# A change to a kernel

A Trainium2 kernel in raw Bass. Each change is traced through the code before it is run; then its result is given, and at the end why.

## The inputs

From the reference program:

~~~python
kernel_name = 'mk_adaln_ffn_d2_seqx_r4_9e93fd'
~~~

The reference program's inputs, by name, type and shape:

~~~text
x: float32 [32, 64, 1024]
cond_128: float32 [32, 128]
fside_S_0: float32 [64]
L0_cond_W0: float32 [128, 128]
L0_cond_b0: float32 [128]
L0_cond_W1: float32 [128, 128]
L0_cond_b1: float32 [128]
L0_cond_W2: float32 [128, 8]
L0_cond_b2: float32 [8]
L0_cond_weight: float32 [8, 64, 64, 1]
L0_cond_bias_k: float32 [8, 64]
L0_ffn_gate: float32 [8, 16]
L0_ffn_kernel: float32 [1024, 1024]
L0_ffn_bias: float32 [1024]
L0_ffn_lora_A: float32 [16, 32, 1024]
L0_ffn_lora_B: float32 [16, 1024, 32]
L0_ffn_lora_A_shared: float32 [32, 1024]
L0_ffn_lora_B_shared: float32 [1024, 32]
L1_cond_weight: float32 [64, 16, 9]
L1_cond_c_weight: float32 [64, 128]
L1_ffn_w12: float32 [2048, 1024]
L1_ffn_b12: float32 [2048]
L1_ffn_w3: float32 [1024, 1024]
L1_ffn_b3: float32 [1024]
~~~

## The kernel

This version passes the check below. Parts that the changes do not touch are left out, as marked.

~~~python
import numpy as np
import concourse.bass as bass
from concourse import mybir
from contextlib import ExitStack
F32 = mybir.dt.float32
F32R = mybir.dt.float32r
ALU = mybir.AluOpType
ACT = mybir.ActivationFunctionType
AX = mybir.AxisListType
P = 128
NB, NC, NL = 32, 64, 1024
ROWS = NB * NC
TILES = ROWS // P
KT = NL // P
HALF = 512
NE, ND = 8, 128
NG, ROWS_G = 8, ROWS // 8
TG = ROWS_G // P
NLORA, RANK = 16, 32
OC = 4
NPART = NC // OC
OCT, R8 = 4, 8
PH, BLK = 8, NL // 8
CG, GRP, TAPS = 16, 4, 9
PAD = TAPS // 2
RB = ROWS // HALF
NJ = NL // P
def layered_kernel(nc, x, cond, fside, c0_w0, c0_b0, c0_w1, c0_b1, c0_w2, c0_b2, c0_weight, c0_bias_k,
                   f0_gate, f0_kernel, f0_bias, lora_a, lora_b, lora_a_s, lora_b_s,
                   c1_weight, c1_c_weight, w12, b12, w3, b3, out):
    ds = bass.ds
    x_rows = x.rearrange("b c l -> (b c) l")
# ... lines 33 to 37 left out
    bias_dram = nc.dram_tensor("bias_scratch", [2, ROWS], F32).ap()
    ctx = ExitStack()
    with ctx:
        BASE = -(-nc.sbuf_base // 64) * 64
        def at(name, shape, kb, dt=F32):
            return nc.alloc_sbuf_tensor_at(name, shape, dt, offset=BASE + int(kb * 1024))
        def sem(name):
            return ctx.enter_context(nc.semaphore(name))
        wk_hi = at("wk_hi", [P, KT, NL], 0, F32R)
        wk_lo = at("wk_lo", [P, KT, NL], 32, F32R)
        NA = (NG + 1) * RANK
        la_hi = at("la_hi", [P, KT, NA], 64, F32R)
        la_lo = at("la_lo", [P, KT, NA], 73, F32R)
        la_g = [at(f"la_g{s}", [P, KT, P], 82 + 4 * s, F32R) for s in range(2)]
        z_2 = [at(f"z_2{s}", [P, ROWS_G], 94 + s, F32R) for s in range(2)]
        y_hi = [at(f"y_hi{s}", [P, TG, KT, P], 96 + 16 * s, F32R) for s in range(2)]
        y_lo = [at(f"y_lo{s}", [P, TG, KT, P], 104 + 16 * s, F32R) for s in range(2)]
        x_in = [at(f"x_in{s}", [P, NL], 128 + 4 * s) for s in range(4)]
# ... lines 56 to 63 left out
        lb_1 = [at(f"lb_1{s}", [P, NL], 158.25 + 4 * s, F32R) for s in range(2)]
        lb_2 = [at(f"lb_2{s}", [P, NL], 182.25 + 4 * s, F32R) for s in range(2)]
        y_bias = at("y_bias", [P, ROWS], 166.25)
        mix = at("mix", [P, TILES, P], 174.25)
        c_bias = at("c_bias", [P, ROWS], 182.25)
        taps = at("taps", [P, GRP, 2, P], 190.25)
        f_bias = at("f_bias", [P, NL], 194.25)
        ident = at("ident", [P, P], 198.25)
        b12_s = at("b12_s", [P, 2, NJ], 198.75)
        b1_j = at("b1_j", [P, 1], 198.875)
        gate_e = at("gate_e", [P, NG, R8], 199)
# ... lines 75 to 81 stand in the diff
        wpad = at("wpad", [NC, 24, CG], 136)
        w9_raw = at("w9_raw", [NC, CG, TAPS], 137.5)
        cw_raw = at("cw_raw", [NC, ND], 138.25)
# ... lines 85 to 90 stand in the diff
            k = next(small)
            for _ in range(-(-4 * int(np.prod(shape[1:])) // 32) - 1):
# ... lines 93 to 95 left out
        emb_s, emb_t = tiny("emb_s", [NB, ND]), tiny("emb_t", [ND, NB])
        cw_t, biask_s = tiny("cw_t", [ND, NC]), tiny("biask_s", [P, NC])
        fside_s = tiny("fside_s", [NB, NC])
        yb_c, cb_c = tiny("yb_c", [NB, NC]), tiny("cb_c", [NB, NC])
        h1_s, h2_s = tiny("h1_s", [P, NB]), tiny("h2_s", [P, NB])
        gate_c, warm = tiny("gate_c", [P, NG]), tiny("warm", [P, 1])
        m_r = [tiny(f"m{n}", [P, n]) for n in (64, 32, 16, 8)]
# ... lines 103 to 123 left out
        ps = ctx.enter_context(nc.psum_tensor("ps", [P, 8 * HALF], F32))
        def bank(n, k=1):
            return ps[:, n * HALF:(n + k) * HALF]
        cond_in = sem("cond_in")
        mlp_in = sem("mlp_in")
        biask_in = sem("biask_in")
        small_in = sem("small_in")
        gate_in, la_in, las_in = sem("gate_in"), sem("la_in"), sem("las_in")
        expert_in, fbias_in, b12_in = sem("expert_in"), sem("fbias_in"), sem("b12_in")
        raw_in = [sem(f"raw_in{s}") for s in range(4)]
        raw_free = sem("raw_free")
        w_in = [sem(f"w_in{s}") for s in range(2)]
        w_free = sem("w_free")
        x_loaded = [sem(f"x_loaded{s}") for s in range(4)]
        lb_loaded = [sem(f"lb_loaded{s}") for s in range(2)]
        consts_made = sem("consts_made")
        mix_zeroed, wpad_zeroed = sem("mix_zeroed"), sem("wpad_zeroed")
        setup_chain = sem("setup_chain")
# ... lines 142 to 144 left out
        lg_mm, nmax_made, exp_made = sem("lg_mm"), sem("nmax_made"), sem("exp_made")
        att_made, att_mm, att_taken = sem("att_made"), sem("att_mm"), sem("att_taken")
# ... lines 147 to 153 stand in the diff
        las_mm, las_hi_made, las_lo_made = sem("las_mm"), sem("las_hi_made"), sem("las_lo_made")
        gate_made = sem("gate_made")
        lbs_turned, lbs_made = sem("lbs_turned"), sem("lbs_made")
        lb_hi_made = sem("lb_hi_made")
        lora_mm = sem("lora_mm")
        lora_taken = sem("lora_taken")
        la_hi_made = sem("la_hi_made")
        lbs_stored, lb_stored = sem("lbs_stored"), [sem(f"lb_stored{n}") for n in range(2)]
        wk_hi_made, wk_lo_made, wk_lo_pool = sem("wk_hi_made"), sem("wk_lo_made"), sem("wk_lo_pool")
        lb_in = [sem(f"lb_in{c}") for c in range(4)]
        lb_turned = sem("lb_turned")
# ... lines 165 to 167 left out
        y_hi_made, y_lo_made = sem("y_hi_made"), sem("y_lo_made")
        z_mm, z_hi_made, z_taken = sem("z_mm"), sem("z_hi_made"), sem("z_taken")
# ... lines 170 to 191 left out
        res_made = sem("res_made")
        o_mm = sem("o_mm")
# ... lines 194 to 209 stand in the diff
        def mix_result(a):
            v = ps[a * NC:(a + 1) * NC, 4 * HALF:].rearrange("p (o c t a) -> p a t c o", o=4 * OC, c=4, a=2)
            return v[:, a]
        def lb_result(n):
            return bank(LB_BANKS[n]).rearrange("p (c q b) -> p c q b", c=2, q=PH)
        def lb_part(hl, n):
            return (lb_c[hl][:, n % 2, :].rearrange("p (c b q) -> p c q b", c=4, q=PH)
                    [:, 2 * (n // 2):2 * (n // 2) + 2])
        block = ctx.enter_context(nc.Block())
        @block.sync
        def _(sp):
            def load_raw(n, src, rows=P):
                if n >= 4:
                    wait_slot(sp, n - 4)
                sp.dma_start(raw[n % 4][0:rows, :], src).then_inc(raw_in[n % 4], 16)
            sp.dma_start(emb_s[:, :], cond).then_inc(cond_in, 16)
            sp.dma_start(w1_s[:, :], c0_w1).then_inc(mlp_in, 16)
            sp.dma_start(w2_s[:, :], c0_w2).then_inc(mlp_in, 16)
# ... lines 228 to 274 stand in the diff
                for hl in range(2):
                    for odd in range(2):
                        sp.dma_start(lb_w[hl, odd, pair], lb_c[hl][64 * odd:64 * odd + 64, pair, :]).then_inc(lb_stored[pair], 16)
            x8_rows = x8_dram.rearrange("k c (t n) e -> n t c k e", n=2 * GRP)
            def store_x1(t, s, made):
                sp.wait_ge(x1_made, made)
                sp.wait_ge(pads_made, 4)
                sp.dma_start(x1_dram[ds(t * P, P), :], slots(x1_t[s])).then_inc(x1_stored[s], 16)
                for n in range(2 * GRP):
                    sp.dma_start(x8_rows[n, ds(t, 1)].rearrange("a c k e -> (a c) k e"),
                                 slots(x1_t[s])[n * CG:(n + 1) * CG, :].rearrange("p (k e) -> p k e", e=BLK + 1)
                                 ).then_inc(x1_stored[s], 16)
            def load_lb(s, src, top):
                for n in range(2):
                    sp.dma_start(lb_1[s][top + n * RANK:top + (n + 1) * RANK, :].bitcast(F32),
                                 src[0:RANK, :]).then_inc(lb_loaded[s], 16)
# ... lines 291 to 298 stand in the diff
            sp.wait_ge(lb_stored[1], 64)
            load_lb(0, group_lb(0), 0)
            sp.wait_ge(y_mm, 4)
            sp.wait_ge(xb_made, 2)
            for t in (4, 5):
                load_x(t, t - 4)
            load_lb(1, group_lb(NG), 2 * RANK)
            load_lb(1, group_lb(1), 0)
            def rows_of_x1(i, first=False):
# ... lines 308 to 325 left out
            def load_w(s, src):
                for q in range(4):
                    dst = raw[s][32 * q:32 * q + 32, :].rearrange("b (m l) -> b m l", m=4)
# ... lines 329 to 340 left out
            def load_x8(cb, s):
                for part in range(2):
                    k0 = (part * 4 + PAD) % PH
# ... lines 344 to 419 left out
        def _(pool):
            pool.memset(ident[:, :], 0.0).then_inc(consts_made, 1)
            pool.wait_ge(consts_made, 1)
            pool.affine_select(out=ident[:, :], in_=ident[:, :], compare_op=ALU.not_equal, fill=1.0,
                               base=0, pattern=[[-1, P]], channel_multiplier=1).then_inc(consts_made, 1)
            pool.memset(sel[:, :], 0.0).then_inc(consts_made, 1)
            pool.wait_ge(consts_made, 3)
# ... lines 427 to 446 stand in the diff
            pool.wait_ge(las_lo_made, 1)
            for s in range(2):
                for src, c0 in ((la_hi, 2 * RANK), (la_lo, 3 * RANK)):
                    pool.tensor_copy(la_g[s][:, :, c0:c0 + RANK], src[:, :, NG * RANK:].bitcast(F32))
                gather_la(s, s)
            fb_v = f_bias[:, :].rearrange("p (b h q) -> p h q b", h=2, q=4)
# ... lines 453 to 460 stand in the diff
                pads = x1_t[s][:, :, :].rearrange("p h e -> p (h e)")
                pool.memset(pads[:, 0:HB].rearrange("p (q b) -> p q b", b=BLK + 1)[:, :, BLK:], 0.0).then_inc(pads_made, 1)
                pool.memset(pads[:, HB:2 * HB].rearrange("p (q b) -> p q b", b=BLK + 1)[:, :, 0:1], 0.0).then_inc(pads_made, 1)
            for t in range(2):
                pool.wait_ge(x_loaded[t], 16)
                x_plus_bias(t, t)
            with pool.Fori(0, 3) as i:
                for k in range(4):
# ... lines 469 to 473 left out
                    pool.wait_ge(x_loaded[(k + 2) % 4], i * 16 + (16 if k < 2 else 32))
                    x_plus_bias((k + 2) % 4, k % 2)
            for t in range(TILES - 4, TILES - 2):
                pool.wait_ge(x1_stored[t % 2], 144 * (t // 2 + 1))
                pool.wait_ge(x_loaded[(t + 2) % 4], 16 * ((t + 2) // 4 + 1))
                x_plus_bias((t + 2) % 4, t % 2)
            pool.wait_ge(b3_in, 16)
            def residual(s, loaded, free):
                pool.wait_ge(x1_loaded[s], loaded)
                if free is not None:
                    pool.wait_ge(out_stored[s], free)
                pool.tensor_tensor(res[s][:, :].rearrange("p (b h q) -> p h q b", h=2, q=4), blocks(x1_in[s]),
                                   b3_s[:, :].rearrange("p (b h q) -> p h q b", h=2, q=4), ALU.add).then_inc(res_made, 1)
# ... lines 487 to 492 left out
        def _(act):
            act.sem_inc(c_taken, 8)
            act.sem_inc(silu_made, 1)
            act.dma_start(w0_s[:, :], c0_w0).then_inc(cond_in, 16)
            with nc.allow_non_contiguous_dma(reason="a few columns of small arrays"):
# ... lines 498 to 503 stand in the diff
                act.wait_ge(lora_mm, n + 1)
                act.activation(la_hi[:, 2 * n:2 * n + 2, 0:NG * RANK],
                               bank(LA_BANKS[n]).rearrange("p (a c) -> p a c", a=2), ACT.Copy).then_inc(la_hi_made, 1)
# ... lines 507 to 510 left out
            act.wait_ge(h2_mm, 1)
            act.activation(h2_s[:, :], bank(0)[:, 96:128], ACT.Gelu, bias=b1_s[:, :]).then_inc(h2_act, 1)
# ... lines 513 to 557 stand in the diff
            for k in range(2, 4):
                split_y(TILES - 4 + k, 1, k % 2)
            def w12_hi_part(j, s, first=False):
                for half in range(2):
                    act.wait_ge(turned, j * 2 + half + 1)
                    if half == 0 and not first:
                        act.wait_ge(g2_mm, j * 4)
                    act.activation(w12_hi[s][:, half, :, :].rearrange("p q m -> p (q m)"), w_t[half][:, :],
                                   ACT.Copy).then_inc(w_hi_made, 1)
            w12_hi_part(0, 0, True)
            with act.Fori(0, 4) as i:
                for k in range(8):
                    act.wait_ge(c_taken, i * 8 + k + 9)
                    act.activation(c_hi[:, ds(i, 1), :, k * NC:(k + 1) * NC].rearrange("p a q (g o) -> p (a q) g o", g=GRP),
                                   c_f[k % 4][:, :].rearrange("p (g q o) -> p q g o", g=GRP, q=PH),
                                   ACT.Copy).then_inc(c_hi_made, 1)
# ... lines 574 to 621 left out
        def _(dve):
            steps = [0]
            def link(ins):
                steps[0] += 1
                ins.then_inc(setup_chain, 1)
                dve.wait_ge(setup_chain, steps[0])
# ... lines 628 to 631 left out
            dve.wait_ge(consts_made, 2)
            for n, m in enumerate(m_r):
                src, w = (m_r[n - 1] if n else ident), m.shape[1]
                link(dve.tensor_tensor(m[:, :], src[:, 0:w], src[:, w:2 * w], ALU.add))
            dve.wait_ge(cond_t, 1)
            dve.tensor_copy(emb_t[:, :], bank(0)[:, 0:NB]).then_inc(emb_taken, 1)
            dve.wait_ge(gate_mm, 1)
            dve.tensor_copy(gate_c[:, :], bank(1)[:, 0:NG]).then_inc(gate_taken, 1)
            dve.wait_ge(gate_taken, 1)
            dve.tensor_tensor(gate_e[:, :, :], gate_c[:, :].unsqueeze(2).to_broadcast([P, NG, R8]),
                              m_r[-1][:, :].unsqueeze(1).to_broadcast([P, NG, R8]), ALU.mult).then_inc(gate_made, 1)
            def la_lo_part(n):
                dve.wait_ge(la_hi_made, n + 1)
                dve.tensor_tensor(la_lo[:, 2 * n:2 * n + 2, 0:NG * RANK], bank(LA_BANKS[n]).rearrange("p (a c) -> p a c", a=2),
# ... lines 646 to 653 stand in the diff
            dve.reduce_max(nmax[:, :], lg[:, :], AX.X, negate=True).then_inc(nmax_made, 1)
            dve.wait_ge(exp_made, 1)
            link(dve.reciprocal(rsum[:, :], esum[:, :]))
            dve.tensor_scalar(att[:, :, :], ex[:, :].unsqueeze(2).to_broadcast([NB, NE, NPART]), rsum[:, :], None,
                              ALU.mult).then_inc(att_made, 1)
            dve.wait_ge(att_mm, 1)
# ... lines 660 to 665 stand in the diff
                dve.wait_ge(part_mm, q + 1)
                dve.tensor_copy(mix_t[:, OC * q:OC * (q + 1), :, :],
                                bank(4 + q)[:, 0:OC * NC].rearrange("p (o i) -> p o i", o=OC).unsqueeze(2)
                                .to_broadcast([P, OC, 2, NC])).then_inc(part_taken, 1)
# ... lines 670 to 686 stand in the diff
                        dve.wait_ge(y_lo_made, t * 2 + h - 1)
# ... lines 688 to 698 stand in the diff
                    dve.wait_ge(u_mm, g * 2 + 2)
                z = bank(6)[:, 0:ROWS_G]
                dve.tensor_copy(z_1[s][:, :], z).then_inc(z_hi_made, 1)
                dve.wait_ge(z_hi_made, g + 1)
                for top in (0, 2 * RANK):
                    a, b = slice(top, top + RANK), slice(top + RANK, top + 2 * RANK)
                    dve.tensor_tensor(z_2[s][a, :], z[a, :], z_1[s][a, :], ALU.subtract)
                    last = dve.tensor_copy(z_2[s][b, :], z_1[s][a, :])
                last.then_inc(z_taken, 1)
            def take_x1(t, s):
                dve.wait_ge(u_mm, t + 5)
# ... lines 710 to 742 stand in the diff
            take_x1(1, 1)
            take_z(1, 1, True)
            def take_group(i, k):
                t, g = i * 4 + 2 * k, i * 2 + k
                take_y(t + 2, 1 - k, 0)
                take_x1(t, 0)
                take_y(t + 3, 1 - k, 1)
                take_x1(t + 1, 1)
                take_z(g + 1, 1 - k)
            dve.wait_ge(bias_rest_loaded, 16)
# ... lines 753 to 877 left out
        def _(pe):
# ... lines 879 to 881 left out
            def mm(o, l, r, start, stop):
                return pe.matmul(o, l, r, start=start, stop=stop)
            def products(o, l_hi, l_lo, r_hi, r_lo, first, last):
                for n, (l, r) in enumerate(((l_hi, r_hi), (l_hi, r_lo), (l_lo, r_hi))):
                    for dst, src in zip(o, r):
                        ins = mm(dst, l, src, first and n == 0, last and n == 2)
                return ins
            def la_result(n):
                dst = bank(LA_BANKS[n])
                for a in range(2):
                    cols = dst[:, a * ROWS_G:(a + 1) * ROWS_G].rearrange("p (g k r) -> p k g r", k=OCT, r=R8)
                    for k in range(OCT):
                        c0 = (2 * n + a) * P
                        last = mm(cols[:, k], la_raw[:, k, c0:c0 + P], gate_e[:, :, :].rearrange("p g r -> p (g r)"),
                                  True, True)
                last.then_inc(lora_mm, 1)
            pe.wait_ge(consts_made, 2)
            pe.wait_ge(cond_in, 48)
            pe.transpose(bank(0)[:, 0:NB], emb_s[:, :], ident[0:NB, 0:NB]).then_inc(cond_t, 1)
            pe.wait_ge(emb_taken, 1)
            mm(bank(0)[:, 64:96], w0_s[:, :], emb_t[:, :], True, True).then_inc(h1_mm, 1)
            pe.wait_ge(consts_made, 4)
            pe.wait_ge(gate_in, 16)
            mm(bank(1)[:, 0:NG], sel[:, :], gate_t[:, :], True, True).then_inc(gate_mm, 1)
            pe.wait_ge(mlp_in, 64)
            pe.wait_ge(h1_act, 1)
            mm(bank(0)[:, 96:128], w1_s[:, :], h1_s[:, :], True, True).then_inc(h2_mm, 1)
            pe.wait_ge(h2_act, 1)
            mm(bank(0)[0:NB, 128:136], h2_s[:, :], w2_s[:, :], True, True).then_inc(lg_mm, 1)
            pe.wait_ge(att_made, 1)
            pe.transpose(bank(0)[:, 160:160 + NB], att[:, :, :].rearrange("b e c -> b (e c)"), ident[0:NB, 0:NB]).then_inc(att_mm, 1)
# ... lines 913 to 918 stand in the diff
                   True, True).then_inc(part_mm, 1)
            for q in range(4):
                pe.wait_ge(part_taken, q + 1)
                for o in range(OC):
# ... lines 923 to 956 stand in the diff
                    if not first:
                        pe.wait_ge(y_taken, t * 2 + h - 1)
                    for k in range(4):
                        c0 = (4 * h + k) * P
                        last = mm(bank(h)[:, k * P:(k + 1) * P], x_in[slot][:, c0:c0 + P],
                                  mix[:, ds(t, 1), :].rearrange("p a r -> p (a r)"), True, True)
                    last.then_inc(y_mm, 1)
            def z_group(g, s, first=False):
                pe.wait_ge(la_gathered, g + 1)
                pe.wait_ge(y_lo_made, g * 4 + 4)
                if not first:
                    pe.wait_ge(z_taken, g)
                dst = bank(6)[:, 0:ROWS_G]
                for k in range(KT):
# ... lines 971 to 989 stand in the diff
            def u_lora(dst, t, s, a, g):
                pe.wait_ge(z_taken, g + 1)
                rows = slice(a * P, (a + 1) * P)
                for z, b in ((z_1, lb_1), (z_2, lb_2)):
# ... lines 994 to 1015 stand in the diff
            u_lora(dst1, 1, 0, 1, 0)
            pe.wait_ge(lora_taken, N_LORA)
            z_group(1, 1)
            def group(i, k):
                t, g = i * 4 + 2 * k, i * 2 + k
                y_tile(t + 2, (2 * k + 2) % 4, i * 16 + (16 if k == 0 else 32))
                u_lora(u_tile(t, k, 0, i * LB_NEXT + LB_FIRST), t, k, 0, g)
                y_tile(t + 3, (2 * k + 3) % 4, i * 16 + (16 if k == 0 else 32))
                u_lora(u_tile(t + 1, k, 1, None), t + 1, k, 1, g)
                z_group(g + 1, 1 - k)
# ... lines 1026 to 1036 left out
            def convolve(i, first=False):
                for k in range(8):
# ... lines 1039 to 1043 left out
                    for g in range(GRP):
                        src, dst = x8[k // 4][:, (k % 4) * GRP + g, :], bank(k)[:, g * P:(g + 1) * P]
                        mm(dst, src[:, 0:BLK], taps[:, g, 0, :], True, False)
                        last = mm(dst, src[:, 1:BLK + 1], taps[:, g, 1, :], False, True)
# ... lines 1048 to 1052 left out
            def gate_step(j, s, first=False):
                pe.wait_ge(w_lo_made, j * 2 + 2)
                for rb in range(RB):
# ... lines 1056 to 1059 left out
                    for half, done in ((0, g1_mm), (1, g2_mm)):
                        for q in range(PH):
                            last = products([bank(2 * rb + half)], w12_hi[s][:, half, q, :], w12_lo[s][:, half, q, :],
# ... lines 1063 to 1102 left out
~~~

## The check

Each version is built for the chip and then run in the instruction-level simulator with its race detector on. The run must end, and the outputs must be finite and agree with the reference within bounds. A version can fail by a data race, a semaphore race, a deadlock, NaN or inf, wrong values, a read of memory that it has not written, or a refusal by the build. The simulator fills memory that was never written with NaN and refuses most reads of bytes that still belong to an earlier tile.

## Change 1, to the kernel above

~~~diff
--- before.py
+++ after.py
@@ -75,7 +75,7 @@
         raw = [at(f"raw{s}", [P, NL], k) for s, k in enumerate((199.75, 203.75, 90, 140))]
         expert = at("expert", [P, OC * NC], 152.25)
         att_s = at("att_s", [P, 4, 4, NB], 153.25)
-        la_raw = at("la_raw", [P, OCT, NL], 112)
+        la_raw = at("la_raw", [P, OCT, NL], 48)
         lb_t = at("lb_t", [P, OCT, 4, PH, 32], 112)
         mix_t = at("mix_t", [P, 4 * OC, 2, NC], 144.25)
         lb_c = [at("lb_c_lo", [P, 2, NL], 182.25), at("lb_c_hi", [P, 2, NL], 158.25)][::-1]
@@ -85,6 +85,7 @@
         lbs_t = at("lbs_t", [RANK, NL], 186.25)
         lbs_c = [at("lbs_hi", [RANK, NL], 158.25), at("lbs_lo", [RANK, NL], 162.25)]
         sel = at("sel", [NLORA, P], 190.25)
+        yb_r, ones = at("yb_r", [P, HALF], 155.25), at("ones", [P, P], 157.25)
         las_raw = at("las_raw", [RANK, NL], 186.25)
         small = iter(range(int(182.25 * 32), int(186.25 * 32)))
         def tiny(name, shape):
@@ -147,7 +148,8 @@
         part_mm, part_taken = sem("part_mm"), sem("part_taken")
         mix_mm, mix_made = sem("mix_mm"), sem("mix_made")
         bias_mm, bias_made = sem("bias_mm"), sem("bias_made")
-        yb_stored, cb_stored, bias_loaded = sem("yb_stored"), sem("cb_stored"), sem("bias_loaded")
+        yb_spread, yb_mm, yb_made = sem("yb_spread"), sem("yb_mm"), sem("yb_made")
+        yb_stored, cb_stored = sem("yb_stored"), sem("cb_stored")
         bias_rest_loaded = sem("bias_rest_loaded")
         c_bias_loaded = [sem(f"c_bias_loaded{s}") for s in range(2)]
         wpad_made, taps_mm, taps_made = sem("wpad_made"), sem("taps_mm"), sem("taps_made")
@@ -194,16 +196,16 @@
         out_made = sem("out_made")
         out_stored = [sem(f"out_stored{s}") for s in range(2)]
         N_LORA = 8
-        LA_BANKS, LB_BANKS = (4, 5, 6, 7), (4, 5, 7, 6)
-        RAW_LBS, RAW_LB = KT, KT + 1
-        POOL_WK = (1, 2)
-        def uses_of_dve(n):
-            return sum(k not in POOL_WK for k in range(n))
+        LA_BANKS, LB_BANKS = (4, 5, 6, 7), (7, 6, 7, 6)
+        RAW_LBS, RAW_LB = 4, KT + 1
+        POOL_WK = (0, 1, 2)
+        def raw_of(k):
+            return k if k < RAW_LBS else k + 1
         def wait_slot(eng, n):
             if n in POOL_WK:
-                eng.wait_ge(wk_lo_pool, POOL_WK.index(n) + 1)
+                eng.wait_ge(wk_lo_pool, n + 1)
             else:
-                eng.wait_ge(raw_free, uses_of_dve(n + 1))
+                eng.wait_ge(raw_free, n + 1 - len(POOL_WK))
         lb_raw = [at(f"lb_raw{s}", [P, NL], 144.25 + 4 * s) for s in range(2)] + [raw[(RAW_LB + c) % 4] for c in range(2)]
         LB_FIRST, LB_NEXT = 96, 48
         W12_USES = 2 * NJ
@@ -228,47 +230,48 @@
             sp.dma_start(expert[:, :], c0_weight.rearrange("k (c o) i a -> (k c) (o i a)", o=OC)).then_inc(expert_in, 16)
             with nc.allow_non_contiguous_dma(reason="a gate of 8 x 16"):
                 sp.dma_start(gate_t[:, :], f0_gate.rearrange("g n -> n g")).then_inc(gate_in, 16)
+            def load_wk(k):
+                load_raw(raw_of(k), f0_kernel[k * P:(k + 1) * P, :])
+            def load_x(t, k):
+                sp.dma_start(x_in[k][:, :], x_rows[ds(t * P, P), :]).then_inc(x_loaded[k], 16)
+            load_wk(0)
+            load_x(0, 0)
             la_v = lora_a.rearrange("n (k r) i -> k n r i", k=OCT)
             for k in range(OCT):
                 sp.dma_start(la_raw[:, k, :], la_v[k]).then_inc(la_in, 16)
-            for t in range(2):
-                sp.dma_start(x_in[t][:, :], x_rows[t * P:(t + 1) * P, :]).then_inc(x_loaded[t], 16)
+            load_wk(1)
+            load_x(1, 1)
+            load_wk(2)
+            load_wk(3)
             def store_bias(n, src, stored):
                 sp.wait_ge(bias_made, n + 1)
                 sp.dma_start(bias_dram[n].rearrange("(b o) -> b o", o=NC), src[:, :]).then_inc(stored, 16)
             store_bias(0, yb_c, yb_stored)
-            load_raw(0, f0_kernel[0:P, :])
-            load_raw(1, f0_kernel[P:2 * P, :])
-            sp.wait_ge(yb_stored, 16)
-            def load_y_bias(r0, r1, loaded):
-                sp.dma_start(y_bias[:, r0:r1], bias_dram[0, r0:r1].partition_broadcast(P)).then_inc(loaded, 16)
-            load_y_bias(0, HALF, bias_loaded)
-            for k in range(2, 4):
-                load_raw(k, f0_kernel[k * P:(k + 1) * P, :])
-            load_y_bias(HALF, ROWS, bias_rest_loaded)
-            store_bias(1, cb_c, cb_stored)
-            load_raw(4, f0_kernel[4 * P:5 * P, :])
             lb_v = lora_b.rearrange("(a n) (c b q) r -> c a b n (q r)", n=4, c=4, b=32)
             def load_lora_b(c):
                 for a in range(4):
                     sp.dma_start(lb_raw[c][32 * a:32 * a + 32, :].rearrange("b (n e) -> b n e", n=4),
                                  lb_v[c, a]).then_inc(lb_in[c], 16)
+            load_raw(RAW_LBS, lora_b_s.rearrange("(b o) r -> b (o r)", b=32), rows=32)
             sp.wait_ge(mix_mm, 4)
             load_lora_b(0)
             load_lora_b(1)
+            load_wk(4)
+            store_bias(1, cb_c, cb_stored)
             for k in range(5, KT):
-                load_raw(k, f0_kernel[k * P:(k + 1) * P, :])
-            sp.wait_ge(taps_mm, 1)
-            sp.dma_start(x_in[2][:, :], x_rows[2 * P:3 * P, :]).then_inc(x_loaded[2], 16)
-            load_raw(RAW_LBS, lora_b_s.rearrange("(b o) r -> b (o r)", b=32), rows=32)
+                load_wk(k)
             for c in (2, 3):
                 wait_slot(sp, RAW_LB + c - 2 - 4)
                 load_lora_b(c)
+            sp.wait_ge(taps_mm, 1)
+            load_x(2, 2)
             sp.wait_ge(lbs_made, 2)
             for hl in range(2):
                 sp.dma_start(lb_dram[NG, hl], lbs_c[hl][:, :]).then_inc(lbs_stored, 16)
-            wait_slot(sp, KT - 1)
-            sp.dma_start(x_in[3][:, :], x_rows[3 * P:4 * P, :]).then_inc(x_loaded[3], 16)
+            wait_slot(sp, raw_of(KT - 2))
+            load_x(3, 3)
+            sp.wait_ge(yb_stored, 16)
+            sp.dma_start(y_bias[:, HALF:], bias_dram[0, HALF:].partition_broadcast(P)).then_inc(bias_rest_loaded, 16)
             lb_w = lb_dram[0:NG].rearrange("g h (k o r) n -> h o k g r n", k=2, o=2)
             for pair in range(2):
                 sp.wait_ge(lora_taken, 4 + pair + 3)
@@ -291,8 +294,6 @@
                 sp.dma_start(lb_2[s][top:top + 2 * RANK, :].bitcast(F32), src).then_inc(lb_loaded[s], 16)
             def group_lb(g):
                 return lb_dram[ds(g, 1)].rearrange("a h r n -> (a h r) n")
-            def load_x(t, k):
-                sp.dma_start(x_in[k][:, :], x_rows[ds(t * P, P), :]).then_inc(x_loaded[k], 16)
             sp.wait_ge(lbs_stored, 32)
             sp.wait_ge(lb_stored[0], 64)
             load_lb(0, group_lb(NG), 2 * RANK)
@@ -427,20 +428,22 @@
             sel_v = sel[:, :].rearrange("n (a r) -> n a r", r=R8)
             pool.affine_select(out=sel_v, in_=sel_v, compare_op=ALU.not_equal, fill=1.0,
                                base=0, pattern=[[-1, NLORA], [0, R8]], channel_multiplier=1).then_inc(consts_made, 1)
-            pool.memset(wpad[:, :, :], 0.0).then_inc(wpad_zeroed, 1)
-            pool.memset(mix[:, :, :], 0.0).then_inc(mix_zeroed, 1)
-            pool.dma_start(biask_s[:, :], c0_bias_k.unsqueeze(1).to_broadcast([NE, NPART, NC])).then_inc(biask_in, 16)
             pool.dma_start(las_raw[:, :], lora_a_s).then_inc(las_in, 16)
             for dst, src in ((cw_raw[:, :], c1_c_weight), (w9_raw[:, :, :], c1_weight),
                              (fside_s[:, :], fside.partition_broadcast(NB))):
                 pool.dma_start(dst, src).then_inc(small_in, 16)
+            pool.memset(ones[:, :], 1.0).then_inc(consts_made, 1)
+            pool.memset(wpad[:, :, :], 0.0).then_inc(wpad_zeroed, 1)
+            pool.memset(mix[:, :, :], 0.0).then_inc(mix_zeroed, 1)
             def gather_la(g, s):
                 for src, c0 in ((la_hi, 0), (la_lo, RANK)):
                     ins = pool.tensor_copy(la_g[s][:, :, c0:c0 + RANK], src[:, :, ds(g * RANK, RANK)].bitcast(F32))
                 ins.then_inc(la_gathered, 1)
-            for n, k in enumerate(POOL_WK):
+            for k in POOL_WK:
                 pool.wait_ge(wk_hi_made, k + 1)
                 pool.tensor_tensor(wk_lo[:, k, :], raw[k % 4][:, :], wk_hi[:, k, :], ALU.subtract).then_inc(wk_lo_pool, 1)
+            pool.wait_ge(lbs_made, 1)
+            pool.tensor_tensor(lbs_c[1][:, :].bitcast(F32R), lbs_t[:, :], lbs_c[0][:, :], ALU.subtract).then_inc(lbs_made, 1)
             pool.wait_ge(la_hi_made, 4)
             pool.wait_ge(lora_taken, 4)
             pool.wait_ge(las_hi_made, 1)
@@ -453,8 +456,6 @@
             def x_plus_bias(slot, s):
                 pool.tensor_tensor(blocks(x1_t[s]), x_in[slot][:, :].rearrange("p (b h q) -> p h q b", h=2, q=4), fb_v,
                                    ALU.add).then_inc(xb_made, 1)
-            pool.wait_ge(lbs_made, 1)
-            pool.tensor_tensor(lbs_c[1][:, :].bitcast(F32R), lbs_t[:, :], lbs_c[0][:, :], ALU.subtract).then_inc(lbs_made, 1)
             pool.wait_ge(fbias_in, 16)
             pool.wait_ge(lb_turned, 2)
             for s in range(2):
@@ -498,6 +499,7 @@
                 act.dma_start(b0_s[:, :], c0_b0.rearrange("(p a) -> p a", a=1)).then_inc(cond_in, 16)
                 act.dma_start(b1_s[:, :], c0_b1.rearrange("(p a) -> p a", a=1)).then_inc(mlp_in, 16)
                 act.dma_start(b2_s[:, :], c0_b2.partition_broadcast(NB)).then_inc(mlp_in, 16)
+            act.dma_start(biask_s[:, :], c0_bias_k.unsqueeze(1).to_broadcast([NE, NPART, NC])).then_inc(biask_in, 16)
             act.wait_ge(consts_made, 2)
             act.activation(warm[:, :], ident[:, 0:1], ACT.Gelu)
             def la_hi_part(n):
@@ -513,45 +515,55 @@
             act.wait_ge(nmax_made, 1)
             act.activation(ex[:, :], lg[:, :], ACT.Exp, bias=nmax[:, :], accum_out=esum[:, :]).then_inc(exp_made, 1)
             def wk_hi_part(k):
-                act.wait_ge(raw_in[k % 4], 16 * (k // 4 + 1))
-                act.activation(wk_hi[:, k, :], raw[k % 4][:, :], ACT.Copy).then_inc(wk_hi_made, 1)
-            act.wait_ge(mix_zeroed, 1)
-            act.wait_ge(mix_mm, 4)
-            act.activation(mix[NC:, :, NC:].rearrange("p t (c o) -> p t c o", c=4), mix_result(1), ACT.Copy).then_inc(mix_made, 1)
-            act.wait_ge(las_mm, 1)
-            act.wait_ge(setup_chain, 7)
-            act.activation(la_hi[:, :, NG * RANK:], bank(1)[:, 256:512].rearrange("p (k r) -> p k r", r=RANK),
-                           ACT.Copy).then_inc(las_hi_made, 1)
+                n = raw_of(k)
+                act.wait_ge(raw_in[n % 4], 16 * (n // 4 + 1))
+                act.activation(wk_hi[:, k, :], raw[n % 4][:, :], ACT.Copy).then_inc(wk_hi_made, 1)
             def split_y(t, s, a):
                 act.wait_ge(u_mm, t + 1)
                 for h in range(2):
                     act.wait_ge(y_taken, t * 2 + h + 1)
                     act.activation(y_hi[s][:, a, 4 * h:4 * h + 4, :].rearrange("p k r -> p (k r)"),
                                    y_f[h][:, :], ACT.Copy).then_inc(y_hi_made, 1)
+            def lb_hi_part(n):
+                act.wait_ge(lora_mm, 4 + n + 1)
+                act.activation(lb_part(0, n).bitcast(F32R), lb_result(n), ACT.Copy).then_inc(lb_hi_made, 1)
             wk_hi_part(0)
+            act.wait_ge(yb_mm, 1)
+            act.activation(y_bias[:, 0:HALF], bank(3), ACT.Copy).then_inc(yb_made, 1)
+            act.wait_ge(mix_zeroed, 1)
+            act.wait_ge(mix_mm, 4)
+            act.activation(mix[NC:, :, NC:].rearrange("p t (c o) -> p t c o", c=4), mix_result(1), ACT.Copy).then_inc(mix_made, 1)
+            wk_hi_part(1)
+            split_y(0, 0, 0)
+            act.wait_ge(las_mm, 1)
+            act.activation(la_hi[:, :, NG * RANK:], bank(3)[:, 0:KT * RANK].rearrange("p (k r) -> p k r", r=RANK),
+                           ACT.Copy).then_inc(las_hi_made, 1)
+            wk_hi_part(2)
+            la_hi_part(0)
+            split_y(1, 0, 1)
+            wk_hi_part(3)
+            la_hi_part(1)
+            act.wait_ge(lbs_turned, 1)
+            act.activation(lbs_c[0][:, :].bitcast(F32R), lbs_t[:, :], ACT.Copy).then_inc(lbs_made, 1)
+            la_hi_part(2)
+            wk_hi_part(4)
+            la_hi_part(3)
+            wk_hi_part(5)
             act.wait_ge(taps_mm, 1)
             for half in range(2):
                 last = act.activation(taps[:, :, half, :].rearrange("p g (q o) -> p g q o", q=PH),
-                                      bank(2 + half).rearrange("p (q g o) -> p g q o", q=PH, g=GRP), ACT.Copy)
+                                      bank(6 + half).rearrange("p (q g o) -> p g q o", q=PH, g=GRP), ACT.Copy)
             last.then_inc(taps_made, 1)
-            split_y(0, 0, 0)
-            for k in range(3):
-                wk_hi_part(k + 1)
-                la_hi_part(k)
-            la_hi_part(3)
-            wk_hi_part(4)
-            split_y(1, 0, 1)
-            for k in range(5, KT):
-                wk_hi_part(k)
+            wk_hi_part(6)
+            act.wait_ge(lbs_stored, 32)
+            lb_hi_part(0)
+            lb_hi_part(1)
+            wk_hi_part(7)
             with nc.allow_non_contiguous_dma(reason="a few columns of small arrays"):
                 act.dma_start(f_bias[:, :], f0_bias.partition_broadcast(P)).then_inc(fbias_in, 16)
                 act.dma_start(b12_s[:, :, :], b12.rearrange("(h p j) -> p h j", h=2, j=NJ)).then_inc(b12_in, 16)
-            act.wait_ge(lbs_turned, 1)
-            act.activation(lbs_c[0][:, :].bitcast(F32R), lbs_t[:, :], ACT.Copy).then_inc(lbs_made, 1)
-            act.wait_ge(lbs_stored, 32)
-            for n in range(4):
-                act.wait_ge(lora_mm, 4 + n + 1)
-                act.activation(lb_part(0, n).bitcast(F32R), lb_result(n), ACT.Copy).then_inc(lb_hi_made, 1)
+            lb_hi_part(2)
+            lb_hi_part(3)
             with act.Fori(0, 3) as i:
                 for k in range(2, 6):
                     split_y(i * 4 + k, (k // 2) % 2, k % 2)
@@ -646,8 +658,8 @@
                                   la_hi[:, 2 * n:2 * n + 2, 0:NG * RANK], ALU.subtract).then_inc(lora_taken, 1)
             def wk_lo_part(k):
                 dve.wait_ge(wk_hi_made, k + 1)
-                dve.tensor_tensor(wk_lo[:, k, :], raw[k % 4][:, :], wk_hi[:, k, :], ALU.subtract).then_inc(wk_lo_made, 1)
-                dve.wait_ge(wk_lo_made, uses_of_dve(k + 1))
+                dve.tensor_tensor(wk_lo[:, k, :], raw[raw_of(k) % 4][:, :], wk_hi[:, k, :], ALU.subtract).then_inc(wk_lo_made, 1)
+                dve.wait_ge(wk_lo_made, k + 1 - len(POOL_WK))
                 dve.sem_inc(raw_free, 1)
             dve.wait_ge(lg_mm, 1)
             link(dve.tensor_tensor(lg[:, :], bank(0)[0:NB, 128:136], b2_s[:, :], ALU.add))
@@ -660,6 +672,12 @@
             dve.tensor_tensor(att_s[:, :, :, :], bank(0)[:, 160:160 + NB].unsqueeze(1).unsqueeze(1).to_broadcast([P, 4, 4, NB]),
                               m_r[2][:, :].rearrange("p (c q) -> p q c", c=4).unsqueeze(3).to_broadcast([P, 4, 4, NB]),
                               ALU.mult).then_inc(att_taken, 1)
+            dve.wait_ge(biask_in, 16)
+            dve.scalar_tensor_tensor(out=yb_r[:, :].rearrange("p (b o) -> p b o", o=NC),
+                                     in0=bank(0)[:, 160:160 + HALF // NC].unsqueeze(2).to_broadcast([P, HALF // NC, NC]),
+                                     scalar=m_r[2][:, 0:1],
+                                     in1=biask_s[:, :].unsqueeze(1).to_broadcast([P, HALF // NC, NC]),
+                                     op0=ALU.mult, op1=ALU.mult).then_inc(yb_spread, 1)
             dve.wait_ge(bias_mm, 1)
             dve.tensor_copy(yb_c[:, :], bank(0)[0:NB, 256:256 + NC]).then_inc(bias_made, 1)
             for q in range(4):
@@ -670,17 +688,7 @@
             dve.wait_ge(mix_zeroed, 1)
             dve.wait_ge(mix_mm, 4)
             dve.tensor_copy(mix[0:NC, :, 0:NC].rearrange("p t (c o) -> p t c o", c=4), mix_result(0)).then_inc(mix_made, 1)
-            dve.wait_ge(las_mm, 1)
-            link(dve.tensor_copy(cw_t[:, :], bank(1)[:, 64:128]))
-            dve.wait_ge(wpad_zeroed, 1)
-            dve.wait_ge(small_in, 48)
-            dve.tensor_copy(wpad[:, 8:8 + TAPS, :], w9_raw[:, :, :].rearrange("o c k -> o k c")).then_inc(wpad_made, 1)
-            dve.wait_ge(bias_mm, 2)
-            dve.tensor_tensor(cb_c[:, :], bank(0)[0:NB, 320:320 + NC], fside_s[:, :], ALU.add).then_inc(bias_made, 1)
-            dve.wait_ge(las_hi_made, 1)
-            dve.tensor_tensor(la_lo[:, :, NG * RANK:], bank(1)[:, 256:512].rearrange("p (k r) -> p k r", r=RANK),
-                              la_hi[:, :, NG * RANK:], ALU.subtract).then_inc(las_lo_made, 1)
-            def take_y(t, s, a, first=False):
+            def add_bias(t, first=False):
                 for h in range(2):
                     dve.wait_ge(y_mm, t * 2 + h + 1)
                     if not first:
@@ -688,11 +696,15 @@
                     dve.tensor_tensor(y_f[h][:, :].rearrange("p (k r) -> p k r", r=P),
                                       bank(h).rearrange("p (k r) -> p k r", r=P),
                                       y_bias[:, ds(t * P, P)].unsqueeze(1).to_broadcast([P, 4, P]), ALU.add).then_inc(y_taken, 1)
+            def y_rest(t, s, a):
                 for h in range(2):
                     dve.wait_ge(y_hi_made, t * 2 + h + 1)
                     dve.tensor_tensor(y_lo[s][:, a, 4 * h:4 * h + 4, :].rearrange("p k r -> p (k r)"),
                                       y_f[h][:, :], y_hi[s][:, a, 4 * h:4 * h + 4, :].rearrange("p k r -> p (k r)"),
                                       ALU.subtract).then_inc(y_lo_made, 1)
+            def take_y(t, s, a):
+                add_bias(t)
+                y_rest(t, s, a)
             def take_z(g, s, first=False):
                 dve.wait_ge(z_mm, g + 1)
                 if not first:
@@ -710,33 +722,55 @@
                 dve.wait_ge(xb_made, t + 1)
                 dve.tensor_tensor(blocks(x1_t[s]), bank(2 + 2 * s, 2).rearrange("p (b h q) -> p h q b", h=2, q=4),
                                   blocks(x1_t[s]), ALU.add).then_inc(x1_made, 1)
-            wk_lo_part(0)
-            dve.wait_ge(bias_loaded, 16)
-            take_y(0, 0, 0, True)
+            def turn_lora_b(c):
+                dve.wait_ge(lb_in[c], 64)
+                src = lb_raw[c][:, :].rearrange("p (n q k r) -> p k q n r", n=4, q=PH, k=OCT)
+                for k in range(OCT):
+                    last = dve.transpose(lb_t[:, k, c], src[:, k])
+                last.then_inc(lb_turned, 1)
+            def lb_lo_part(n):
+                dve.wait_ge(lb_hi_made, n + 1)
+                dve.tensor_tensor(lb_part(1, n).bitcast(F32R), lb_result(n), lb_part(0, n), ALU.subtract).then_inc(lora_taken, 1)
+            dve.wait_ge(yb_made, 1)
+            add_bias(0, True)
+            dve.wait_ge(las_mm, 1)
+            link(dve.tensor_copy(cw_t[:, :], bank(2)[:, 0:NC]))
+            y_rest(0, 0, 0)
+            dve.wait_ge(wpad_zeroed, 1)
+            dve.wait_ge(small_in, 48)
+            dve.tensor_copy(wpad[:, 8:8 + TAPS, :], w9_raw[:, :, :].rearrange("o c k -> o k c")).then_inc(wpad_made, 1)
+            dve.wait_ge(las_hi_made, 1)
+            dve.tensor_tensor(la_lo[:, :, NG * RANK:], bank(3)[:, 0:KT * RANK].rearrange("p (k r) -> p k r", r=RANK),
+                              la_hi[:, :, NG * RANK:], ALU.subtract).then_inc(las_lo_made, 1)
             la_lo_part(0)
+            dve.wait_ge(bias_mm, 2)
+            dve.tensor_tensor(cb_c[:, :], bank(2)[0:NB, NC:2 * NC], fside_s[:, :], ALU.add).then_inc(bias_made, 1)
+            take_y(1, 0, 1)
+            wk_lo_part(3)
             la_lo_part(1)
-            wk_lo_part(3)
-            la_lo_part(2)
-            la_lo_part(3)
-            wk_lo_part(4)
-            take_y(1, 0, 1)
-            for k in range(5, KT):
-                wk_lo_part(k)
             dve.wait_ge(raw_in[RAW_LBS % 4], 16 * (RAW_LBS // 4 + 1))
             dve.transpose(lbs_t[:, :].rearrange("p (b o q) -> p o q b", b=32, q=PH),
                           raw[RAW_LBS % 4][0:32, :].rearrange("p (o q r) -> p o q r", r=RANK, q=PH)).then_inc(lbs_turned, 1)
             dve.wait_ge(lbs_turned, 1)
             dve.sem_inc(raw_free, 1)
-            for c in range(4):
-                dve.wait_ge(lb_in[c], 64)
-                src = lb_raw[c][:, :].rearrange("p (n q k r) -> p k q n r", n=4, q=PH, k=OCT)
-                for k in range(OCT):
-                    last = dve.transpose(lb_t[:, k, c], src[:, k])
-                last.then_inc(lb_turned, 1)
+            la_lo_part(2)
+            turn_lora_b(0)
+            la_lo_part(3)
+            dve.wait_ge(lora_mm, 4)
+            wk_lo_part(4)
+            turn_lora_b(1)
+            wk_lo_part(5)
+            wk_lo_part(6)
+            dve.wait_ge(cb_stored, 16)
+            dve.wait_ge(lbs_made, 2)
+            lb_lo_part(0)
+            lb_lo_part(1)
+            wk_lo_part(7)
+            turn_lora_b(2)
+            turn_lora_b(3)
             take_z(0, 0, True)
-            for n in range(4):
-                dve.wait_ge(lb_hi_made, n + 1)
-                dve.tensor_tensor(lb_part(1, n).bitcast(F32R), lb_result(n), lb_part(0, n), ALU.subtract).then_inc(lora_taken, 1)
+            lb_lo_part(2)
+            lb_lo_part(3)
             take_y(2, 1, 0)
             take_y(3, 1, 1)
             take_x1(0, 0)
@@ -913,6 +947,9 @@
             pe.wait_ge(att_taken, 1)
             pe.wait_ge(biask_in, 16)
             mm(bank(0)[0:NB, 256:256 + NC], att_s[:, 0, 0, :], biask_s[:, :], True, True).then_inc(bias_mm, 1)
+            pe.wait_ge(consts_made, 5)
+            pe.wait_ge(yb_spread, 1)
+            mm(bank(3), ones[:, :], yb_r[:, :], True, True).then_inc(yb_mm, 1)
             pe.wait_ge(expert_in, 16)
             for q in range(4):
                 mm(bank(4 + q)[:, 0:OC * NC], att_s[:, q, :, :].rearrange("p c b -> p (c b)"), expert[:, :],
@@ -923,34 +960,39 @@
                     last = pe.transpose(bank(4 + q)[:, o * P:(o + 1) * P],
                                         mix_t[:, OC * q + o, :, :].rearrange("p d i -> p (d i)"), ident[:, :])
                 last.then_inc(mix_mm, 1)
-            pe.wait_ge(gate_made, 1)
-            pe.wait_ge(small_in, 48)
-            pe.wait_ge(las_in, 16)
-            pe.transpose(bank(1)[:, 64:128], cw_raw[:, :], ident[0:NC, 0:NC])
-            for k in range(KT):
-                last = pe.transpose(bank(1)[:, 256 + k * RANK:256 + (k + 1) * RANK], las_raw[:, k * P:(k + 1) * P],
-                                    ident[0:RANK, 0:RANK])
-            last.then_inc(las_mm, 1)
-            pe.wait_ge(setup_chain, 7)
-            mm(bank(0)[0:NB, 320:320 + NC], emb_t[:, :], cw_t[:, :], True, True).then_inc(bias_mm, 1)
-            pe.wait_ge(wpad_made, 1)
-            for half in range(2):
-                for q in range(PH):
-                    k0 = 8 + 8 * half - q
-                    last = pe.transpose(bank(2 + half)[:, q * NC:(q + 1) * NC],
-                                        wpad[:, k0:k0 + PH, :].rearrange("o k c -> o (k c)"), ident[0:NC, 0:NC])
-            last.then_inc(taps_mm, 1)
-            def lb_results():
-                for n in range(4):
-                    pe.wait_ge(lb_turned, 2 * (n // 2) + 2)
-                    if n == 3:
-                        pe.wait_ge(z_taken, 1)
-                    dst = bank(LB_BANKS[n])
-                    for odd in range(2):
-                        src = lb_t[:, 2 * (n % 2) + odd, 2 * (n // 2):2 * (n // 2) + 2].rearrange("p c q b -> p (c q b)")
-                        last = mm(dst[64 * odd:64 * odd + 64, :], gate_e[:, :, :].rearrange("p g r -> p (g r)"), src,
-                                  True, True)
-                    last.then_inc(lora_mm, 1)
+            def small_turns():
+                pe.wait_ge(small_in, 48)
+                pe.wait_ge(las_in, 16)
+                pe.wait_ge(yb_made, 1)
+                pe.transpose(bank(2)[:, 0:NC], cw_raw[:, :], ident[0:NC, 0:NC])
+                for k in range(KT):
+                    last = pe.transpose(bank(3)[:, k * RANK:(k + 1) * RANK], las_raw[:, k * P:(k + 1) * P],
+                                        ident[0:RANK, 0:RANK])
+                last.then_inc(las_mm, 1)
+            def conv_bias():
+                pe.wait_ge(setup_chain, 7)
+                mm(bank(2)[0:NB, NC:2 * NC], emb_t[:, :], cw_t[:, :], True, True).then_inc(bias_mm, 1)
+            def turn_taps():
+                pe.wait_ge(wpad_made, 1)
+                pe.wait_ge(lora_taken, 4)
+                for half in range(2):
+                    for q in range(PH):
+                        k0 = 8 + 8 * half - q
+                        last = pe.transpose(bank(6 + half)[:, q * NC:(q + 1) * NC],
+                                            wpad[:, k0:k0 + PH, :].rearrange("o k c -> o (k c)"), ident[0:NC, 0:NC])
+                last.then_inc(taps_mm, 1)
+            def lb_result_mm(n):
+                pe.wait_ge(lb_turned, 2 * (n // 2) + 2)
+                if n >= 2:
+                    pe.wait_ge(lora_taken, 4 + n - 1)
+                if n == 3:
+                    pe.wait_ge(z_taken, 1)
+                dst = bank(LB_BANKS[n])
+                for odd in range(2):
+                    src = lb_t[:, 2 * (n % 2) + odd, 2 * (n // 2):2 * (n // 2) + 2].rearrange("p c q b -> p (c q b)")
+                    last = mm(dst[64 * odd:64 * odd + 64, :], gate_e[:, :, :].rearrange("p g r -> p (g r)"), src,
+                              True, True)
+                last.then_inc(lora_mm, 1)
             def y_tile(t, slot, loaded, first=False):
                 pe.wait_ge(x_loaded[slot], loaded)
                 for h in range(2):
@@ -971,19 +1013,17 @@
                     mm(dst, la_g[s][:, k, :], y_hi[s][:, :, k, :], k == 0, False)
                     last = mm(dst, la_g[s][:, k, :], y_lo[s][:, :, k, :], False, k == KT - 1)
                 last.then_inc(z_mm, 1)
-            def u_tile(t, s, a, lb_value, first=False):
+            def u_step(k, s, a):
+                dst = [bank(2 + 2 * a), bank(3 + 2 * a)]
+                products(dst, y_hi[s][:, a, k, :], y_lo[s][:, a, k, :],
+                         [wk_hi[:, k, 0:HALF], wk_hi[:, k, HALF:]], [wk_lo[:, k, 0:HALF], wk_lo[:, k, HALF:]],
+                         k == 0, False)
+                return dst
+            def u_tile(t, s, a, lb_value):
                 pe.wait_ge(y_lo_made, t * 2 + 2)
                 pe.wait_ge(x1_made, t + 1)
-                dst = [bank(2 + 2 * a), bank(3 + 2 * a)]
                 for k in range(KT):
-                    if first:
-                        if k in POOL_WK:
-                            pe.wait_ge(wk_lo_pool, POOL_WK.index(k) + 1)
-                        else:
-                            pe.wait_ge(wk_lo_made, uses_of_dve(k + 1))
-                    products(dst, y_hi[s][:, a, k, :], y_lo[s][:, a, k, :],
-                             [wk_hi[:, k, 0:HALF], wk_hi[:, k, HALF:]], [wk_lo[:, k, 0:HALF], wk_lo[:, k, HALF:]],
-                             k == 0, False)
+                    dst = u_step(k, s, a)
                 if lb_value is not None:
                     pe.wait_ge(lb_loaded[s], lb_value)
                 return dst
@@ -994,22 +1034,48 @@
                     for half in range(2):
                         last = mm(dst[half], z[s][:, rows], b[s][:, half * HALF:(half + 1) * HALF], False, b is lb_2)
                 last.then_inc(u_mm, 1)
+            def first_u(a, k):
+                pe.wait_ge(y_lo_made, 2 * a + 1 + k // 4)
+                if k in POOL_WK:
+                    pe.wait_ge(wk_lo_pool, k + 1)
+                else:
+                    pe.wait_ge(wk_lo_made, k + 1 - len(POOL_WK))
+                return u_step(k, 0, a)
             pe.wait_ge(mix_made, 2)
+            pe.wait_ge(bias_made, 1)
+            y_tile(0, 0, 16, True)
+            small_turns()
+            pe.wait_ge(gate_made, 1)
+            pe.wait_ge(la_in, 16 * OCT)
+            la_result(0)
+            y_tile(1, 1, 16)
+            conv_bias()
+            la_result(1)
+            pe.wait_ge(las_lo_made, 1)
             pe.wait_ge(bias_made, 2)
-            pe.wait_ge(las_lo_made, 1)
-            y_tile(0, 0, 16, True)
-            y_tile(1, 1, 16)
-            pe.wait_ge(la_in, 16 * OCT)
-            for n in range(4):
-                la_result(n)
-            pe.wait_ge(taps_made, 1)
-            dst = u_tile(0, 0, 0, None, True)
+            first_u(0, 0)
+            first_u(0, 1)
+            la_result(2)
+            first_u(0, 2)
+            la_result(3)
+            pe.wait_ge(lora_taken, 2)
+            for k in range(3):
+                first_u(1, k)
+            for k in range(3, 5):
+                dst, dst1 = first_u(0, k), first_u(1, k)
+            turn_taps()
+            for k in range(5, 7):
+                dst, dst1 = first_u(0, k), first_u(1, k)
+                if k == 5:
+                    pe.wait_ge(taps_made, 1)
+                    lb_result_mm(0)
+                    lb_result_mm(1)
+            dst, dst1 = first_u(0, 7), first_u(1, 7)
+            pe.wait_ge(lora_taken, 4 + 2)
+            z_group(0, 0, True)
+            lb_result_mm(2)
             y_tile(2, 2, 16)
-            pe.wait_ge(lora_taken, 4)
-            z_group(0, 0, True)
-            lb_results()
-            pe.wait_ge(lora_taken, N_LORA - 2)
-            dst1 = u_tile(1, 0, 1, None)
+            lb_result_mm(3)
             y_tile(3, 3, 16)
             pe.wait_ge(lb_loaded[0], LB_FIRST)
             u_lora(dst, 0, 0, 0, 0)
~~~

### Trace

1. Diff, in order.
- `la_raw` moves from 112 to 48.
- `yb_r` (155.25) and `ones` (157.25) are new.
- Semaphores `yb_spread`, `yb_mm`, `yb_made` replace `bias_loaded`.
- `LB_BANKS` becomes (7,6,7,6), `RAW_LBS` 4, `POOL_WK` (0,1,2); `raw_of` and `wait_slot` are renumbered.
- SP: `f0_kernel` loads move earlier, only the second half of `y_bias` is loaded, and `yb_stored` is awaited late.
- Pool: `ones` memset, three `wk_lo` parts, the `lbs` subtraction earlier.
- ACT: the `biask_s` load, a copy of bank 3 into `y_bias`, all parts reordered.
- DVE: a new `scalar_tensor_tensor` from bank 0 into `yb_r`; `take_y` split; order changed.
- PE: new `yb_mm` into bank 3; small transposes in banks 2 and 3; taps in 6 and 7; `first_u` interleaves two tiles.

2. `la_raw`, 16 KiB at 48..64, lies on `wk_lo` (32..64), on k = 4..7. Can `wk_lo_part(4)` overwrite it before PE has read it? DVE runs `dve.wait_ge(lora_mm, 4)` before that part, and `lora_mm` 4 follows `la_result(3)`. Parts 0..2 (Pool) and 3 end at 48. Closed.

3. Raw slots: `raw_of` gives 0,1,2,3,5,6,7,8 with 4 for `lora_b_s`. `wait_slot(3)` asks `raw_free` 1, `wait_slot(4)` 2, `wait_slot(5)` 3, `wait_slot(7)` 5. DVE increments after parts 3, lbs, 4, 5, 6, 7, so 1..6 name raws 3,4,5,6,7,8. `raw_in[0]` runs 16, 32, 48, and `wk_hi_part(7)` asks 16*(8//4+1) = 48. `wk_lo_made` for k=3 is 1 and for k=7 is 5, matching `first_u`. The counts agree.

4. Deadlock?
- SP passes `bias_made` 1, then `wk_lo_pool` 1 and `mix_mm` 4. It goes on through `wk_lo_pool` 2, `bias_made` 2, `wk_lo_pool` 3 and `raw_free` 1, 2, 3, 4, then `taps_mm` and `lbs_made` 2.
- `raw_free` 4 is `wk_lo_part(5)`, which needs raw 6, loaded before those waits.
- ACT's `wk_hi_part(6)` follows `taps_mm`. PE reaches `turn_taps` after k=4, which needs `wk_lo_part(4)` and so `lora_mm` 4, already issued.
- `lb_hi_part(0)` needs `lbs_stored` 32, behind `raw_free` 4 only; `lb_result_mm(0)` needs `lb_turned` 2, done before part 5.
- `z_group(0)` needs `lora_taken` 6 from `lb_lo_part(1)`; `lb_result_mm(3)` needs `z_taken` 1, and `take_z` stands before `lb_lo_part(2)`.
No cycle appears.

5. `lb_lo_part(0)` writes the first 2 KiB at 182.25, over small arrays, `yb_c` and `cb_c` among them. DVE waits `cb_stored` 16 but not `yb_stored`, which SP awaits only later. Is the DMA read of `yb_c` over? Both stores leave SP's queue with the same shape, [32, 64], so they use the same engines. The Trainium skill's DMA page says that when a later descriptor of a queue completes, an earlier one has finished reading. On the chip the read is over; how the detector counts it is not printed. A weak doubt remains. `lbs_t` and `lbs_c` are covered by `lbs_made` 2 and `lbs_stored` 32.

6. New value. `yb_r[p, b, o]` = attention × `m_r[2][:, 0:1]` × `biask_s`, and `att_s[:, 0, 0, :]` uses the same mask column (q=0, c=0). Summing over partitions through `ones` gives rows 0..511 on every partition. Tiles 0..3 need exactly these 512; later tiles use the half behind `bias_rest_loaded`. `ones` is the fifth `consts_made`, which PE awaits. Operands: one PSUM input, one SBUF input, an SBUF scalar, and an output to SBUF. Legal, and the values are right.

7. PSUM bank 0 around the new instruction. DVE code:
`... op` with `.then_inc(att_taken, 1)`, then `dve.wait_ge(biask_in, 16)`, then `dve.scalar_tensor_tensor(... in0=bank(0)[:, 160:160 + HALF // NC] ...).then_inc(yb_spread, 1)`.
PE code:
`pe.wait_ge(att_taken, 1)`, `pe.wait_ge(biask_in, 16)`, `mm(bank(0)[0:NB, 256:256 + NC], ...).then_inc(bias_mm, 1)`; only afterwards `pe.wait_ge(yb_spread, 1)`.
Does anything order the DVE read and the PE write? `att_taken` comes from the tensor_tensor before the new read. `biask_in` is a DMA count both engines await. `yb_spread` is awaited after the bias matmul, and DVE's `bias_mm` wait stands after the new read. So nothing orders them.

8. Do they meet in one bank and quadrant? The read covers partitions 0..127, columns 160..167. The write covers partitions 0..31, columns 256..319. Both are bank 0, quadrant 0. The bytes are disjoint, but the Trainium skill's PSUM page says that a TensorE write and a VectorE access of one bank and quadrant at the same time raise a collision even at disjoint columns, so the guard must be per bank × quadrant. Both instructions are released by the completion of the same tensor_tensor, so they start close together, and the DVE one streams 512 elements. Overlap is the expected schedule. This one stays open: a fault.

9. The other banks.
- Bank 3: the transposes wait `yb_made`; `first_u(0, 0)` waits `las_lo_made` 1.
- Bank 2: `first_u` waits `bias_made` 2.
- Banks 4 and 5: `lora_taken` 2 before `first_u(1, 0)`.
- Banks 6 and 7: `turn_taps` waits `lora_taken` 4, `lb_result_mm(0)` waits `taps_made`, `lb_result_mm(2)` waits `lora_taken` 5, `z_group` waits 6.
- Bank 0 later: `y_tile(0, ...)` waits `bias_made` 1, after both DVE reads.
All ordered.

10. SBUF of `yb_r` and `ones`: `att_s` ends at 155.25, `yb_r` at 157.25, `ones` at 157.75, below 158.25. The buffers of lines 56 to 63 and 103 to 123 are left out, so overlap with them cannot be judged.

11. Weighing: the counts, slots and waits hold together, and the `yb_c` doubt is weak. The bank 0 conflict between the new `scalar_tensor_tensor` and the bias matmul follows from printed lines, comes early, and no wait closes it. The forecast is a race report on PSUM bank 0; a pass would need the detector to look only at overlapping bytes.

Verdict before the run: it fails with a data race (chance of passing: 24 in 100).

### Result

The version failed with a data race.

~~~text
PsumBankConflict: PSUM bank conflict (core 0): PE WRITE(ps) and the earlier DVE READ(ps) both use PSUM bank 0, partitions 0-31, and nothing orders them: the earlier instruction is DVE instruction #13 and engine PE is only synchronized with DVE instructions through #12.
Prior Instruction I-1524 : DVE TensorScalarPtr wait:S[biask_in]>=16 out=[dt.float32@yb_r_102_set:[[512, 128], [1, 512]]] in=[dt.float32@ps_set+160:[[4096, 128], [1, 8], [0, 64]], dt.float32@m16_120_set:[[16, 128], [1, 1]], dt.float32@biask_s_110_set:[[64, 128], [0, 8], [1, 64]]] op0=AluOpType.mult reverse0=False op1=AluOpType.mult reverse1=False apply_transpose=False is_tensor_scalar_addr=False is_scalar_tensor_tensor=True is_tensor_tensor_scan=False negate_second_output=False  update:S[yb_spread]++1
Current Instruction I-2664 :  PE Matmult wait:S[biask_in]>=16 out=[dt.float32@ps_set+256:[[4096, 32], [1, 64]]] in=[dt.float32@biask_s_110_set:[[64, 128], [1, 64]], dt.float32@att_s_89_set:[[512, 128], [1, 32]]] start_tensor_calc=True stop_tensor_calc=True tile_size=(128, 32) tile_position=(0, 0)  update:S[bias_mm]++1
~~~

## Trying a fix

Steps 7 and 8 found this fault: DVE instruction #13, the TensorScalarPtr read of ps+160, against PE's Matmult write at ps+256, both in PSUM bank 0, partitions 0-31, with PE synchronized only through #12. PE's wait for yb_spread must precede the bias matmul. Step 5's doubt gets a direct wait for yb_stored as well.

~~~diff
--- before.py
+++ after.py
@@ -762,4 +762,5 @@
             wk_lo_part(5)
             wk_lo_part(6)
+            dve.wait_ge(yb_stored, 16)
             dve.wait_ge(cb_stored, 16)
             dve.wait_ge(lbs_made, 2)
@@ -947,7 +948,7 @@
             pe.wait_ge(att_taken, 1)
             pe.wait_ge(biask_in, 16)
+            pe.wait_ge(yb_spread, 1)
             mm(bank(0)[0:NB, 256:256 + NC], att_s[:, 0, 0, :], biask_s[:, :], True, True).then_inc(bias_mm, 1)
             pe.wait_ge(consts_made, 5)
-            pe.wait_ge(yb_spread, 1)
             mm(bank(3), ones[:, :], yb_r[:, :], True, True).then_inc(yb_mm, 1)
             pe.wait_ge(expert_in, 16)
~~~

The bias matmul now starts after the DVE read that increments yb_spread. That read needs only att_mm and biask_in, and DVE waits for bias_mm later, so no cycle arises. The yb_mm matmul stays behind the moved wait. The yb_stored wait asks for one store already issued before cb_stored, and changes no count. The remaining risk is a second fault in left-out buffers or in the reordered start, which this early stop may have hidden. Chance of passing: 80 in 100.

The patched version passed the check.

The pass bears out the moved wait: PE issues the bias matmul only after the read that raises `yb_spread`, so the fault is cured, though the patched version was not run on a chip. The new instruction stays; its overlap with this matmul is given up. The `yb_stored` wait was not tested alone, so neither a need for it nor step 5's doubt is shown. The printed lines show no other place to mend.

## Why change 1 failed

The deciding rule, from the message and the Trainium skill's PSUM page, is that two engines are kept apart by bank and quadrant, not by address. Before the change, `att_taken` came from the last DVE read of bank 0 ahead of the bias matmul, so PE's existing wait covered it. On a chip, if the accesses overlap, the page reports an error and mostly wrong read data, even at disjoint columns.

The trace in hindsight. Steps 7 and 8 decided it.

Step 5's inference is sound at "so they use the same engines": `store_bias` gives both stores the same 32 rows on SP, hence 16 engines each. Within one queue of one engine a later packet's write comes after an earlier packet's read, so `cb_stored` 16 already covers the read of `yb_c`. The patched version also waits for `yb_stored`, so its pass does not show how the detector counts the order without that wait.

Step 4 is false at "behind `raw_free` 4 only": SP also waits for `taps_mm` 1 and `lbs_made` 2 before the stores that raise `lbs_stored`. The slip is harmless, since ACT itself waits for `taps_mm` before `lb_hi_part(0)`, and the second `lbs_made` comes from earlier work of Pool.

Steps 1 and 6 speak of a second half of `y_bias`, but `y_bias[:, HALF:]` is 1536 of 2048 columns. The conclusion of step 6 is untouched, as tiles 0 to 3 use the first 512.

Step 10 left overlap with left-out buffers unjudged. In the patched version the checker accepts these placements, and the counts and waits of steps 2 to 4 and 9.

To carry over. When a change adds an access to a PSUM bank, check that every access by another engine to that bank and quadrant, at any column, is ordered before or after it. A wait orders the other engine after the new access only if the increments it counts include that access's own or one ordered after it; an increment of an earlier instruction does not.
